# A change to a kernel

A Trainium2 kernel in Tile for eight cores. Each change is traced through the code before it is run; then its result is given, and at the end why.

## The inputs

From the reference program:

~~~python
kernel_name = 'mk_adj_preln_d2_adj_512_76e627'
~~~

The reference program's inputs, by name, type and shape, before any split over the cores:

~~~text
x: bfloat16 [4096, 512]
adj: bfloat16 [4096, 4096]
L0_gnn_W: bfloat16 [512, 512]
L1_gnn_weight: bfloat16 [512, 512]
L1_gnn_bias: bfloat16 [512]
L1_gnn_node_w: bfloat16 [512, 1]
L1_gnn_edge_w: bfloat16 [512, 512]
~~~

## The kernel

This version passes the check below.

~~~python
import contextlib
from concourse import bass, mybir, masks
AF = mybir.ActivationFunctionType
OP = mybir.AluOpType
AX = mybir.AxisListType
BF = mybir.dt.bfloat16
F32 = mybir.dt.float32
NB = 4
CLIP = 0.99999988079071044921875
ZMAX = 8.31776618957519531250
LNSET = "natural_log_exp_and_others"
def input_shard_spec():
    c = ("core_a", "core_b", "hbm")
    return {"x": (c, None), "adj": (c, None)}
def kernel(tc, ins, outs):
    nc = tc.nc
    x, adj, out = ins["x"], ins["adj"], outs[0]
    with (
        tc.sbuf_pool(name="st", bufs=1) as st,
        tc.sbuf_pool(name="wk", bufs=1) as wk,
        tc.sbuf_pool(name="ov", bufs=1) as ov,
        tc.psum_pool(name="ps", bufs=1) as ps,
    ):
        xs = st.tile([128, NB, 512], BF, name="xs")
        w0 = ov.tile([128, 4, 512], BF, name="w0", offset=20480)
        we = ov.tile([128, 4, 512], BF, name="we", offset=65792)
        w1 = ov.tile([128, 4, 512], BF, name="w1", offset=69888)
        nw = st.tile([128, 512], BF, name="nw")
        bi = st.tile([128, 512], BF, name="bi")
        ab = [st.tile([128, 8, NB, 128], BF, name="ab%d" % b) for b in range(NB)]
        idb = st.tile([128, 128], BF, name="idb")
        idf = st.tile([128, 128], F32, name="idf")
        onf = st.tile([128, 128], F32, name="onf")
        cst = st.tile([128, 2], F32, name="cst")
        heA = [st.tile([128, 8, 512], BF, name="heA%d" % b) for b in range(NB)]
        supA = [st.tile([128, 8, 514], BF, name="supA%d" % b) for b in range(NB)]
        at = [ov.tile([128, 32, 128], BF, name="at%d" % b, offset=b * 8192) for b in range(NB)]
        xA = [ov.tile([128, 8, 516], BF, name="xA%d" % k, offset=32768 + k * 8256) for k in range(NB)]
        wu = ov.tile([128, 512], BF, name="wu", offset=0)
        nc.vector.memset(wu[:], 1.0)
        for k in range(NB):
            nc.sync.dma_start(out=xs[:, k, :], in_=x[k * 128:(k + 1) * 128, :])
        nc.sync.dma_start(out=w0[:], in_=ins["L0_gnn_W"].rearrange("(k p) d -> p k d", p=128))
        def behind(dma, ins_):
            if ins_ is not None:
                tc.add_manual_dep(dma.ins, ins_.ins.name, mybir.DependencyInfo(mybir.DependencyClass.Sync, mybir.DependencyReason.DATA), reason="queue order")
        def load_adj(b, after=None):
            behind(nc.sync.dma_start(out=ab[b][:].rearrange("p r k c -> p (r k c)"), in_=adj[b * 128:(b + 1) * 128, :]), after)
        def load_rest(after):
            behind(nc.sync.dma_start(out=we[:], in_=ins["L1_gnn_edge_w"].rearrange("(k p) d -> p k d", p=128)), after)
            behind(nc.sync.dma_start(out=w1[:], in_=ins["L1_gnn_weight"].rearrange("(k p) d -> p k d", p=128)), after)
            behind(nc.sync.dma_start(out=nw[:], in_=ins["L1_gnn_node_w"][:, :].rearrange("d o -> o d").broadcast_to([128, 512])), after)
            behind(nc.sync.dma_start(out=bi[:], in_=ins["L1_gnn_bias"][:].unsqueeze(0).broadcast_to([128, 512])), after)
        load_adj(0)
        load_adj(1)
        load_adj(2)
        masks.make_identity(nc, idb[:])
        masks.make_identity(nc, idf[:])
        nc.vector.memset(onf[:], 1.0)
        nc.vector.memset(cst[:, 0:1], 1e-5)
        nc.vector.memset(cst[:, 1:2], 1.0)
        eps, one = cst[:, 0:1], cst[:, 1:2]
        nc.scalar.preload_act_table_set(LNSET)
        def small(name, n=1, bufs=2):
            return wk.tile([128, n], F32, name=name, tag=name, bufs=bufs)
        def tr_ps(name):
            return ps.tile([128, 1024], BF, name=name, tag="tr", bufs=2)
        def acc_ps(name):
            return ps.tile([128, 512], F32, name=name, tag="acc", bufs=4)
        def mm_ps(name):
            return ps.tile([128, 512], F32, name=name, tag="mm", bufs=2)
        shared = [t[:] for t in (*xA, *heA, *supA)]
        ET = mybir.EngineType
        with contextlib.ExitStack() as stk:
            stk.enter_context(tc.manual_schedule(engines={ET.PE, ET.DVE, ET.Activation}))
            ccs = stk.enter_context(contextlib.ExitStack())
            cc = ccs.enter_context(tc.collective(replica_groups=[list(range(8))], shared_outs=shared, sems=12))
            sx, sh, ss = (cc.sems[4 * i:4 * i + 4] for i in range(3))
            def gather(dst, src, sem, pat="R p f -> S p R f"):
                n = cc.remote_dma_broadcast_einops(dst, src, remote_sem=sem, repeat=pat)
                cc.wait_inc(sem, n, acquire=[dst])
            mv = small("mv", 2 * NB, 1)
            hh = small("hh", NB, 1)
            qq = small("qq", NB, 1)
            h0 = {}
            t0s = {}
            mxp = {}
            hs = []
            wp = mm_ps("wp")
            for i in range(9):
                nc.tensor.matmul(wp[:], wu[:, 0:128], wu[:], start=True, stop=True)
            def stat(k):
                s6 = small("s6", 6)
                nc.vector.bn_stats(s6[:], xs[:, k, :])
                nc.vector.bn_aggr(mv[:, 2 * k:2 * k + 2], s6[:])
            def relu0(k):
                h = wk.tile([128, 512], BF, name="h", tag="h", bufs=2)
                nc.vector.tensor_scalar(h[:], xs[:, k, :], mv[:, 2 * k:2 * k + 1], 0.0, op0=OP.subtract, op1=OP.max)
                tp = tr_ps("tpx")
                for d in range(4):
                    nc.tensor.transpose(tp[:, d * 128:(d + 1) * 128], h[:, d * 128:(d + 1) * 128], idb[:])
                h0[k], t0s[k] = h, tp
            def sqh(k):
                jk2 = wk.tile([128, 512], BF, name="jk2", tag="jk2", bufs=1)
                nc.scalar.activation(jk2[:], h0[k][:], AF.Square, accum_out=hh[:, k:k + 1])
            def mxk(k):
                hT = wk.tile([128, 512], BF, name="hT", tag="hT", bufs=2)
                nc.vector.tensor_copy(hT[:], t0s[k][:, 0:512])
                mp = acc_ps("mxp") if k < 2 else mm_ps("mxp")
                for d in range(4):
                    nc.tensor.matmul(mp[:], hT[:, d * 128:(d + 1) * 128], w0[:, d, :], start=d == 0, stop=d == 3)
                mxp[k] = mp
            def sqm(k):
                jk2 = wk.tile([128, 512], BF, name="jk2", tag="jk2", bufs=1)
                nc.scalar.activation(jk2[:], mxp[k][:], AF.Square, accum_out=qq[:, k:k + 1])
            sent = {}
            def scal(p):
                ks = slice(2 * p, 2 * p + 2)
                vv = mv[:].rearrange("p (k t) -> p k t", t=2)[:, ks, 1]
                lnv = small("lnv", 2)
                nc.scalar.activation(lnv[:], vv, AF.Ln, bias=eps)
                r2 = small("r2", 2)
                nc.scalar.activation(r2[:], lnv[:], AF.Exp, scale=-1.0)
                yield
                xn2 = small("xn2", 2)
                nc.vector.tensor_mul(xn2[:], hh[:, ks], r2[:])
                nc.vector.tensor_scalar_max(xn2[:], xn2[:], 1e-20)
                yield
                lx = small("lx", 2)
                nc.scalar.activation(lx[:], xn2[:], AF.Ln)
                cx = small("cx", 2)
                nc.scalar.activation(cx[:], lx[:], AF.Exp, scale=0.5)
                yield
                nc.vector.tensor_scalar_min(cx[:], cx[:], CLIP)
                yield
                l1 = small("l1", 2)
                l2 = small("l2", 2)
                nc.scalar.activation(l1[:], cx[:], AF.Ln, bias=one)
                nc.scalar.activation(l2[:], cx[:], AF.Ln, bias=one, scale=-1.0)
                yield
                ar = small("ar", 4)
                nc.vector.tensor_sub(ar[:, 0:2], l1[:], l2[:])
                nc.vector.tensor_sub(ar[:, 2:4], l2[:], l1[:])
                yield
                mn2 = small("mn2", 2)
                nz = small("nz", 2)
                nc.vector.tensor_mul(mn2[:], qq[:, ks], r2[:])
                nc.vector.tensor_scalar_max(mn2[:], mn2[:], 1e-20)
                nc.vector.tensor_scalar(nz[:], mn2[:], 1e-20, 0.5, op0=OP.is_gt, op1=OP.mult)
                lm = small("lm", 2)
                nc.scalar.activation(lm[:], mn2[:], AF.Ln)
                yield
                dl = small("dl", 4)
                nc.vector.tensor_sub(dl[:, 0:2], lm[:], lx[:])
                nc.vector.scalar_tensor_tensor(dl[:, 2:4], lm[:], -1.0, lnv[:], op0=OP.mult, op1=OP.subtract)
                yield
                rr = small("rr", 4)
                nc.scalar.activation(rr[:], dl[:], AF.Exp, scale=0.5)
                yield
                ag = small("ag", 4)
                nc.vector.tensor_mul(ag[:, 0:2], rr[:, 0:2], ar[:, 0:2])
                nc.vector.tensor_mul(ag[:, 2:4], rr[:, 0:2], ar[:, 2:4])
                nc.vector.tensor_mul(nz[:], nz[:], rr[:, 2:4])
                ee = small("ee", 4)
                nc.scalar.activation(ee[:], ag[:], AF.Exp)
                yield
                cf = small("cf", 2)
                gm = small("gm", 2)
                nc.vector.tensor_sub(cf[:], ee[:, 0:2], ee[:, 2:4])
                nc.vector.tensor_add(gm[:], ee[:, 0:2], ee[:, 2:4])
                nc.vector.tensor_mul(cf[:], cf[:], nz[:])
                nc.vector.tensor_scalar(gm[:], gm[:], 0.5, 1e-15 - 1.0, op0=OP.mult, op1=OP.max)
                sks = []
                for j in range(2):
                    k = 2 * p + j
                    sk = ov.tile([128, 516], BF, name="xsend%d" % k, offset=24576 + k * 1056)
                    nc.gpsimd.memset(sk[:, 258:260], 1.0)
                    sks.append(sk)
                    nc.scalar.mul(sk[:, 260:516], mxp[k][:, 256:512], cf[:, j:j + 1])
                    nc.vector.tensor_copy(sk[:, 256:257], gm[:, j:j + 1])
                    nc.vector.tensor_scalar_mul(sk[:, 0:256], mxp[k][:, 0:256], cf[:, j:j + 1])
                    sent[k] = nc.vector.tensor_sub(sk[:, 257:258], gm[:, j:j + 1], sk[:, 256:257])
                    gather(xA[k][:], sk[:], sx[k])
                    yield
            def trans(b, ks=range(NB), eng=None, tag="tr"):
                for k in ks:
                    tp = ps.tile([128, 1024], BF, name="tpa", tag=tag, bufs=2)
                    for r in range(8):
                        nc.tensor.transpose(tp[:, r * 128:(r + 1) * 128], ab[b][:, r, k, :], idb[:])
                    dst = at[b][:, k * 8:(k + 1) * 8, :].rearrange("p r c -> p (r c)")
                    if (k % 2 if eng is None else eng):
                        nc.scalar.copy(dst, tp[:])
                    else:
                        nc.vector.tensor_copy(dst, tp[:])
            def step(g, n=1):
                for _ in range(n):
                    while next(g, 1) == 0:
                        pass
            def both(ga, na, gb, nb):
                while na > 0 or nb > 0:
                    if na > 0:
                        na -= next(ga, 99) != 0
                    if nb > 0:
                        nb -= next(gb, 99) != 0
            stat(0)
            relu0(0)
            sqh(0)
            stat(1)
            relu0(1)
            sqh(1)
            mxk(0)
            g = scal(0)
            step(g)
            stat(2)
            mxk(1)
            step(g)
            step(g)
            sqm(0)
            step(g)
            step(g)
            sqm(1)
            relu0(2)
            step(g)
            step(g)
            step(g)
            mxk(2)
            step(g)
            step(g)
            step(g)
            step(g, 99)
            sqh(2)
            stat(3)
            relu0(3)
            trans(0, (0,), 1)
            sqh(3)
            mxk(3)
            trans(1, (0,), 0)
            trans(0, (1,), 1)
            g = scal(1)
            trans(1, (1,), 0)
            sqm(2)
            step(g)
            sqm(3)
            load_adj(3, sent[1])
            def blocks(dst, src):
                for p in range(4):
                    for a in range(4):
                        nc.sync.dma_start(out=dst[32 * a:32 * a + 32, p * 1024:(p + 1) * 1024], in_=src[32 * p:32 * p + 32, a * 1024:(a + 1) * 1024])
            def turn(dst, src, t0):
                nc.vector.transpose(dst[:].rearrange("p (a i t) -> p t a i", a=4, t=32)[:, t0:t0 + 8], src.rearrange("p (t a j) -> p t a j", t=8, a=4))
            a5 = {}
            def transd(b, q):
                if q == 0:
                    a5[b] = ov.tile([128, 4096], BF, name="a5_%d" % b, offset=73984 + 8192 * (b - 2))
                turn(a5[b], ab[b][:].rearrange("p r k c -> p (r k c)")[:, q * 1024:(q + 1) * 1024], 8 * q)
                if q == 3:
                    blocks(at[b][:].rearrange("p t c -> p (t c)"), a5[b])
            accs = {}
            def aggr(b, k):
                if k == 0:
                    accs[b] = tuple(ps.tile([128, 512], F32, name=n, tag="tr" if b == 2 else "acc", bufs=2 if b == 2 else 4) for n in ("accL", "accR"))
                aL, aR = accs[b]
                for r in range(8):
                    lw = at[b][:, k * 8 + r, :] if b < 2 else at[b][:].rearrange("p t c -> p (t c)").rearrange("p (c t) -> p t c", t=32)[:, r * 4 + k]
                    s, e = k + r == 0, k * 8 + r == 31
                    nc.tensor.matmul(aL[:, 0:259], lw, xA[k][:, r, 0:259], start=s, stop=e)
                    nc.tensor.matmul(aR[:, 0:256], lw, xA[k][:, r, 260:516], start=s, stop=e)
            nsc = [small("nsc%d" % b, 1, 1) for b in range(NB)]
            x2, heS, supS = {}, {}, {}
            def late(b):
                x2[b] = ov.tile([128, 512], F32, name="x2_%d" % b, offset=73984 + b * 2048)
                heS[b] = ov.tile([128, 512], BF, name="heS%d" % b, offset=82176 + b * 1024)
                supS[b] = ov.tile([128, 514], BF, name="supS%d" % b, offset=86272 + b * 1056)
            hts = {}
            def mida(b):
                aL, aR = accs[b]
                rs = wk.tile([128, 512], F32, name="rs", tag="rs", bufs=2)
                jk2 = wk.tile([128, 512], BF, name="jk2", tag="jk2", bufs=1)
                n2 = small("n2", 2)
                nc.scalar.activation(jk2[:, 0:256], aL[:, 0:256], AF.Square, accum_out=n2[:, 0:1])
                yield 0
                nc.scalar.activation(jk2[:, 256:512], aR[:, 0:256], AF.Square, accum_out=n2[:, 1:2])
                yield 0
                da = small("da", 3)
                pos = small("pos")
                sg = small("sg")
                rd = small("rd")
                rd2 = small("rd2")
                ha = small("ha")
                nc.vector.tensor_copy(da[:, 1:3], aL[:, 257:259])
                yield 0
                nc.vector.tensor_add(da[:, 0:1], aL[:, 256:257], da[:, 1:2])
                yield 0
                nc.vector.tensor_scalar(ha[:], da[:, 2:3], 0.0, 2.0, op0=OP.is_ge, op1=OP.mult)
                yield 0
                nc.vector.tensor_scalar(pos[:], da[:, 0:1], 0.0, 2.0, op0=OP.is_ge, op1=OP.mult)
                yield 0
                nc.vector.tensor_scalar_add(ha[:], ha[:], -1.0)
                yield 0
                nc.vector.tensor_scalar_add(pos[:], pos[:], -1.0)
                yield 0
                nc.vector.tensor_mul(sg[:], pos[:], ha[:])
                yield 0
                nc.vector.tensor_scalar(rd[:], da[:, 0:1], pos[:], 1e-10, op0=OP.mult, op1=OP.max)
                yield 0
                nc.vector.tensor_scalar(ha[:], da[:, 2:3], ha[:], 0.5, op0=OP.mult, op1=OP.mult)
                yield 0
                nc.vector.reciprocal(rd[:], rd[:])
                yield 0
                nc.scalar.activation(rs[:, 0:256], aL[:, 0:256], AF.Relu, scale=sg[:])
                yield 0
                nc.vector.tensor_scalar(rs[:, 256:512], aR[:, 0:256], sg[:], 0.0, op0=OP.mult, op1=OP.max)
                yield 0
                nc.vector.scalar_tensor_tensor(rd2[:], rd[:], -1.0, rd[:], op0=OP.mult, op1=OP.mult)
                yield 0
                yield 1
                pp = small("pp")
                q2 = small("q2", 2)
                sqr = small("sqr")
                nc.vector.tensor_scalar(sqr[:], n2[:, 0:1], n2[:, 1:2], rd2[:], op0=OP.add, op1=OP.mult)
                yield 0
                nc.vector.tensor_scalar(q2[:, 0:1], sqr[:], 1.0, 1e-10, op0=OP.add, op1=OP.max)
                yield 0
                nc.vector.tensor_scalar(q2[:, 1:2], sqr[:], -1.0, 1e-37, op0=OP.mult, op1=OP.max)
                yield 0
                yield 1
                lq = small("lq", 2)
                nc.scalar.activation(lq[:], q2[:], AF.Ln)
                yield 0
                sq = small("sq", 2)
                nc.scalar.activation(sq[:], lq[:], AF.Exp, scale=0.5)
                yield 0
                jk3 = wk.tile([128, 512], BF, name="jk2", tag="jk2", bufs=1)
                nc.scalar.activation(jk3[:], rs[:], AF.Square, accum_out=pp[:])
                yield 0
                yield 1
                f = small("f")
                nc.vector.tensor_scalar_add(f[:], sq[:, 0:1], 1.0)
                yield 0
                nc.vector.reciprocal(f[:], f[:])
                yield 0
                na = small("na")
                nc.vector.tensor_scalar(na[:], f[:], sq[:, 1:2], 1e-10, op0=OP.mult, op1=OP.max)
                yield 0
                c = small("c")
                nc.vector.tensor_scalar_min(c[:], na[:], CLIP)
                yield 0
                nc.vector.reciprocal(na[:], na[:])
                yield 0
                t1 = small("t1")
                nc.vector.tensor_scalar(t1[:], f[:], rd[:], na[:], op0=OP.mult, op1=OP.mult)
                yield 0
                yield 1
                la = small("la")
                lb = small("lb")
                nc.scalar.activation(la[:], c[:], AF.Ln, bias=one)
                yield 0
                nc.scalar.activation(lb[:], c[:], AF.Ln, bias=one, scale=-1.0)
                yield 0
                nc.vector.tensor_scalar_max(pp[:], pp[:], 1e-37)
                yield 0
                rp = small("rp")
                nc.scalar.activation(rp[:], pp[:], AF.Ln)
                yield 0
                nc.scalar.activation(rp[:], rp[:], AF.Exp, scale=0.5)
                yield 0
                yield 1
                z = small("z")
                nc.vector.tensor_scalar(z[:], la[:], lb[:], ha[:], op0=OP.subtract, op1=OP.mult)
                yield 0
                kz = small("kz", 2)
                nc.vector.tensor_scalar(kz[:, 0:1], z[:], ZMAX, t1[:], op0=OP.min, op1=OP.mult)
                yield 0
                un = small("un")
                nc.vector.tensor_scalar(un[:], kz[:, 0:1], rp[:], 1e-10, op0=OP.mult, op1=OP.max)
                yield 0
                nc.vector.tensor_scalar_mul(kz[:, 1:2], kz[:, 0:1], -1.0)
                yield 0
                yield 1
                ev = small("ev")
                nc.scalar.activation(ev[:], un[:], AF.Exp, scale=-2.0)
                yield 0
                yield 1
                dn = small("dn")
                nc.vector.scalar_tensor_tensor(dn[:], ev[:], 1.0, un[:], op0=OP.add, op1=OP.mult)
                yield 0
                nu = small("nu")
                nc.vector.tensor_scalar(nu[:], ev[:], kz[:, 1:2], kz[:, 0:1], op0=OP.mult, op1=OP.add)
                yield 0
                nc.vector.reciprocal(dn[:], dn[:])
                yield 0
                nc.vector.tensor_mul(nu[:], nu[:], dn[:])
                yield 0
                yield 1
                nc.vector.scalar_tensor_tensor(x2[b][:], rs[:], nu[:], xs[:, b, :], op0=OP.mult, op1=OP.add)
                yield 0
                s6 = small("s6", 6)
                nc.vector.bn_stats(s6[:], x2[b][:])
                yield 0
                m2 = small("m2", 2)
                nc.vector.bn_aggr(m2[:], s6[:])
                yield 0
                yield 1
                lv = small("lv")
                nc.scalar.activation(lv[:], m2[:, 1:2], AF.Ln, bias=eps)
                yield 0
                rsd = small("rsd")
                nc.scalar.activation(rsd[:], lv[:], AF.Exp, scale=-0.5)
                yield 0
                yield 1
                nmr = small("nmr")
                nc.vector.scalar_tensor_tensor(nmr[:], m2[:, 0:1], -1.0, rsd[:], op0=OP.mult, op1=OP.mult)
                yield 0
                h = wk.tile([128, 512], BF, name="h", tag="h", bufs=2)
                nc.scalar.activation(h[:], x2[b][:], AF.Relu, bias=nmr[:], scale=rsd[:])
                yield 0
                nc.gpsimd.tensor_tensor(x2[b][:], x2[b][:], bi[:], op=OP.add)
                yield 0
                hs.append(h)
            tps = {}
            def midt(b):
                tp = ps.tile([128, 1024], BF, name="tph", tag="mm", bufs=2)
                for d in range(4):
                    nc.tensor.transpose(tp[:, d * 128:(d + 1) * 128], hs[b][:, d * 128:(d + 1) * 128], idb[:])
                tps["t", b] = tp
            def midtc(b):
                hT = wk.tile([128, 512], BF, name="hT", tag="hT", bufs=2)
                nc.scalar.copy(hT[:], tps["t", b][:, 0:512])
                hts[b] = hT
            def midb(b):
                hT = hts[b]
                hp = mm_ps("hp")
                for m in range(4):
                    for d in range(4):
                        nc.tensor.matmul(hp[:, m * 128:(m + 1) * 128], we[:, d, m * 128:(m + 1) * 128], hT[:, d * 128:(d + 1) * 128], start=d == 0, stop=d == 3)
                tps["b", b] = hp
            def midbc(b):
                nc.scalar.copy(heS[b][:], tps["b", b][:])
                gather(heA[b][:], heS[b][:], sh[b])
            def nodew(b):
                jk = wk.tile([128, 512], BF, name="jk", tag="jk", bufs=1)
                nc.vector.tensor_tensor_reduce(jk[:], hs[b][:], nw[:], 1.0, 0.0, OP.mult, OP.add, accum_out=nsc[b][:])
                nc.vector.tensor_copy(supS[b][:, 512:513], nsc[b][:])
                nc.vector.tensor_sub(supS[b][:, 513:514], nsc[b][:], supS[b][:, 512:513])
            def midc(b):
                hT = hts[b]
                sp = mm_ps("sp")
                for d in range(4):
                    nc.tensor.matmul(sp[:], hT[:, d * 128:(d + 1) * 128], w1[:, d, :], start=d == 0, stop=d == 3)
                tps["c", b] = sp
            def midcc(b):
                nc.scalar.copy(supS[b][:, 0:512], tps["c", b][:])
                gather(supA[b][:], supS[b][:], ss[b])
            es = {}
            cm = [small("cm%d" % b, 8, 1) for b in range(NB)]
            mks = {}
            def mask(b, k):
                mk = ov.tile([128, 8, 128], BF, name="mk", tag="mk", bufs=3, offset=49152)
                nc.vector.tensor_scalar(mk[:], ab[b][:, :, k, :], 0.0, -9e15, op0=OP.is_le, op1=OP.mult)
                mks[b, k] = mk
            def edge(b, k, g=None, n=2):
                if (b, k) not in mks:
                    mask(b, k)
                mk = mks[b, k]
                es[b, k] = ov.tile([128, 1024], F32, name="es%d_%d" % (b, k), offset=(b % 3) * 16384 + k * 4096)
                for f in range(2):
                    ep = acc_ps("ep")
                    for m in range(4):
                        nc.tensor.matmul(ep[:], heS[b][:, m * 128:(m + 1) * 128], heA[k][:, 4 * f:4 * f + 4, m * 128:(m + 1) * 128], start=m == 0, stop=m == 3)
                    nc.vector.tensor_tensor_reduce(
                        es[b, k][:, f * 512:(f + 1) * 512], ep[:], mk[:, 4 * f:4 * f + 4, :].rearrange("p r c -> p (r c)"),
                        1.0, -3e38, OP.add, OP.max, accum_out=cm[b][:, 2 * k + f:2 * k + f + 1])
                    if g is not None:
                        step(g, n)
            natt = []
            def node():
                sa = small("sa", 32, 1)
                for k in range(NB):
                    nc.vector.tensor_add(sa[:, k * 8:(k + 1) * 8], supA[k][:, :, 512], supA[k][:, :, 513])
                m1 = small("m1", 1, 1)
                nc.vector.tensor_reduce(m1[:], sa[:], axis=AX.X, op=OP.max)
                yield
                tpm = mm_ps("tpm")
                nc.tensor.transpose(tpm[0:1, 0:128], m1[:], idf[:])
                g1 = small("g1", 1, 1)
                nc.vector.tensor_reduce(g1[0:1, :], tpm[0:1, 0:128], axis=AX.X, op=OP.max, negate=True)
                yield
                bp = mm_ps("bp")
                nc.tensor.matmul(bp[:, 0:1], onf[0:1, :], g1[0:1, :], start=True, stop=True)
                ng = small("ng", 1, 1)
                nc.vector.tensor_copy(ng[:], bp[:, 0:1])
                se = small("se", 1, 1)
                nc.scalar.activation(sa[:], sa[:], AF.Exp, bias=ng[:], accum_out=se[:])
                for b in range(NB):
                    a = small("natt%d" % b, 1, 1)
                    nc.scalar.activation(a[:], nsc[b][:], AF.Exp, bias=ng[:])
                    natt.append(a)
                yield
                tb = mm_ps("tb")
                nc.tensor.matmul(tb[:, 0:1], onf[:], se[:], start=True, stop=True)
                rt = small("rt", 1, 1)
                nc.vector.reciprocal(rt[:], tb[:, 0:1])
                for b in range(NB):
                    nc.vector.tensor_mul(natt[b][:], natt[b][:], rt[:])
                yield
            pvs = {}
            dss = {}
            nms = {}
            pts = {}
            ebs = {}
            def expo(b, k):
                if k == 0:
                    nms[b] = small("nm")
                    nc.vector.tensor_reduce(nms[b][:], cm[b][:], axis=AX.X, op=OP.max, negate=True)
                    dss[b] = small("ds", 4)
                eb = ov.tile([128, 8, 128], BF, name="eb", tag="eb", bufs=4, offset=55296)
                nc.scalar.activation(eb[:].rearrange("p r c -> p (r c)"), es[b, k][:], AF.Exp, bias=nms[b][:], accum_out=dss[b][:, k:k + 1])
                ebs[b, k] = eb
            def mula(b, k):
                eb = ebs[b, k]
                nc.vector.tensor_mul(eb[:], eb[:], ab[b][:, :, k, :])
            def tran(b, k):
                eb = ebs[b, k]
                tp = tr_ps("tpp")
                for r in range(8):
                    nc.tensor.transpose(tp[:, r * 128:(r + 1) * 128], eb[:, r, :], idb[:])
                pt = ov.tile([128, 1024], BF, name="pt", tag="pt", bufs=4, offset=65792)
                nc.vector.tensor_copy(pt[:], tp[:])
                pts[b, k] = pt
            p5, p6 = {}, {}
            def trand(b, k):
                if k == 0:
                    p5[b] = ov.tile([128, 4096], BF, name="p5_%d" % b, offset=16384 * (b - 1))
                    p6[b] = ov.tile([128, 4096], BF, name="p6_%d" % b, offset=16384 * (b - 1) + 8192)
                turn(p5[b], ebs[b, k][:].rearrange("p r c -> p (r c)"), 8 * k)
                if k == NB - 1:
                    blocks(p6[b], p5[b])
            dens = {}
            def fin(b, c0, c1, pv):
                n = c1 - c0
                ob = wk.tile([128, 512], BF, name="ob", tag="h", bufs=2)
                nc.vector.scalar_tensor_tensor(ob[:, 0:n], pv[:, 0:n], dens[b][:], x2[b][:, c0:c1], op0=OP.mult, op1=OP.add)
                dst = heA[b][:].rearrange("p r c -> p (r c)")[:, 8 * c0:8 * c1].rearrange("p (r c) -> p r c", r=8)
                i = so[b] if c0 == 0 else so[NB]
                m = cc2.remote_dma_broadcast_einops(dst, ob[:, 0:n], remote_sem=i, repeat="R p f -> S p R f")
                cc2.wait_inc(i, m, acquire=[dst])
                nc.sync.dma_start(out=out.rearrange("(r k p) d -> k p r d", p=128, k=NB)[b][:, :, c0:c1], in_=dst)
            def pvm(b, k, c0=0, c1=512):
                if k == 0:
                    pvs[b] = mm_ps("pv")
                pv = pvs[b]
                for r in range(8):
                    lw = pts[b, k][:, r * 128:(r + 1) * 128] if b < 2 else p6[b][:].rearrange("p (c t) -> p t c", t=32)[:, k * 8 + r]
                    nc.tensor.matmul(pv[:, 0:c1 - c0], lw, supA[k][:, r, c0:c1], start=k + r == 0, stop=k * 8 + r == 31)
                if k == NB - 1:
                    if c0 == 0:
                        den = small("den")
                        nc.vector.tensor_reduce(den[:], dss[b][:], axis=AX.X, op=OP.add)
                        nc.vector.reciprocal(den[:], den[:])
                        nc.vector.tensor_mul(den[:], den[:], natt[b][:])
                        dens[b] = den
                    fin(b, c0, c1, pv)
            def run(*gs):
                live = list(gs)
                while live:
                    live = [q for q in live if next(q, live) is not live]
            step(g, 99)
            load_rest(sent[3])
            aggr(0, 0)
            aggr(1, 0)
            trans(0, (2,), 0)
            trans(1, (2,), 1)
            aggr(0, 1)
            trans(0, (3,), 0)
            trans(1, (3,), 1)
            aggr(1, 1)
            for b in (2, 3):
                for q in range(4):
                    transd(b, q)
            for b in range(NB):
                late(b)
            aggr(0, 2)
            aggr(0, 3)
            g0 = mida(0)
            step(g0, 5)
            aggr(1, 2)
            aggr(1, 3)
            g1 = mida(1)
            both(g0, 99, g1, 6)
            for k in range(NB):
                aggr(2, k)
            g2 = mida(2)
            midt(0)
            step(g1)
            midtc(0)
            step(g1)
            nodew(0)
            aggr(3, 0)
            midb(0)
            both(g1, 2, g2, 2)
            midbc(0)
            both(g1, 99, g2, 2)
            aggr(3, 1)
            aggr(3, 2)
            midt(1)
            step(g2, 1)
            midtc(1)
            step(g2, 1)
            nodew(1)
            step(g2, 1)
            mask(0, 0)
            step(g2, 1)
            aggr(3, 3)
            midb(1)
            mask(1, 0)
            step(g2, 1)
            midbc(1)
            step(g2, 99)
            mask(0, 1)
            g3 = mida(3)
            midc(0)
            step(g3)
            midcc(0)
            step(g3)
            edge(0, 0)
            midt(2)
            step(g3)
            midtc(2)
            step(g3)
            edge(1, 0, g3, 1)
            midb(2)
            midc(1)
            midbc(2)
            step(g3)
            midcc(1)
            edge(0, 1, g3, 1)
            step(g3, 99)
            edge(1, 1)
            nodew(2)
            midc(2)
            midcc(2)
            edge(2, 0)
            midt(3)
            midtc(3)
            nodew(3)
            edge(2, 1)
            midb(3)
            midbc(3)
            midc(3)
            midcc(3)
            edge(0, 2)
            edge(1, 2)
            edge(2, 2)
            edge(0, 3)
            steps = [(b, k) for b in range(NB) for k in range(NB)]
            expo(0, 0)
            edge(1, 3)
            expo(0, 1)
            mula(0, 0)
            edge(2, 3)
            expo(0, 2)
            mula(0, 1)
            gn = node()
            step(gn)
            edge(3, 0)
            expo(0, 3)
            mula(0, 2)
            edge(3, 1)
            step(gn)
            mula(0, 3)
            edge(3, 2)
            step(gn)
            tran(0, 0)
            edge(3, 3)
            step(gn)
            ccs.close()
            cc2 = stk.enter_context(tc.collective(replica_groups=[list(range(8))], shared_outs=[t[:] for t in heA], sems=5))
            so = cc2.sems
            tran(0, 1)
            for n in range(8):
                if n < 6:
                    tran(*steps[n + 2])
                expo(*steps[n + 4])
                mula(*steps[n + 4])
                if n >= 4:
                    trand(*steps[n + 4])
                pvm(*steps[n])
            for n in range(12, 16):
                expo(*steps[n])
                mula(*steps[n])
                trand(*steps[n])
            for k in range(NB):
                pvm(2, k)
            for c0 in (0, 256):
                for k in range(NB):
                    pvm(3, k, c0, c0 + 256)
~~~

## The check

Each version is built for the chip and then run in the instruction-level simulator with its race detector on. The run must end, and the outputs must be finite and agree with the reference within bounds. A version can fail by a data race, a semaphore race, a deadlock, NaN or inf, wrong values, a read of memory that it has not written, or a refusal by the build. The simulator fills memory that was never written with NaN and refuses most reads of bytes that still belong to an earlier tile. Tile gives a tile its slot at its first write; tiles of one tag take their slots in the order in which the code first writes them, while other ready work may be reordered; a deadlock over slots is found when the kernel is built.

## Change 1, to the kernel above

~~~diff
--- before.py
+++ after.py
@@ -53,7 +53,6 @@
             behind(nc.sync.dma_start(out=bi[:], in_=ins["L1_gnn_bias"][:].unsqueeze(0).broadcast_to([128, 512])), after)
         load_adj(0)
         load_adj(1)
-        load_adj(2)
         masks.make_identity(nc, idb[:])
         masks.make_identity(nc, idf[:])
         nc.vector.memset(onf[:], 1.0)
@@ -228,24 +227,25 @@
             step(g)
             step(g)
             step(g, 99)
-            sqh(2)
+            load_adj(2, sent[1])
+            trans(0, (0,), 1)
+            trans(1, (0,), 0)
             stat(3)
             relu0(3)
-            trans(0, (0,), 1)
+            sqh(2)
+            mxk(3)
             sqh(3)
-            mxk(3)
-            trans(1, (0,), 0)
             trans(0, (1,), 1)
             g = scal(1)
+            step(g)
+            sqm(2)
             trans(1, (1,), 0)
-            sqm(2)
-            step(g)
             sqm(3)
             load_adj(3, sent[1])
             def blocks(dst, src):
                 for p in range(4):
                     for a in range(4):
-                        nc.sync.dma_start(out=dst[32 * a:32 * a + 32, p * 1024:(p + 1) * 1024], in_=src[32 * p:32 * p + 32, a * 1024:(a + 1) * 1024])
+                        (nc.sync if (p + a) % 2 else nc.gpsimd).dma_start(out=dst[32 * a:32 * a + 32, p * 1024:(p + 1) * 1024], in_=src[32 * p:32 * p + 32, a * 1024:(a + 1) * 1024])
             def turn(dst, src, t0):
                 nc.vector.transpose(dst[:].rearrange("p (a i t) -> p t a i", a=4, t=32)[:, t0:t0 + 8], src.rearrange("p (t a j) -> p t a j", t=8, a=4))
             a5 = {}
@@ -464,7 +464,7 @@
                 mk = mks[b, k]
                 es[b, k] = ov.tile([128, 1024], F32, name="es%d_%d" % (b, k), offset=(b % 3) * 16384 + k * 4096)
                 for f in range(2):
-                    ep = acc_ps("ep")
+                    ep = ps.tile([128, 512], F32, name="ep", tag="tr" if b == 1 and k < 2 else "acc", bufs=2 if b == 1 and k < 2 else 4)
                     for m in range(4):
                         nc.tensor.matmul(ep[:], heS[b][:, m * 128:(m + 1) * 128], heA[k][:, 4 * f:4 * f + 4, m * 128:(m + 1) * 128], start=m == 0, stop=m == 3)
                     nc.vector.tensor_tensor_reduce(
@@ -510,10 +510,10 @@
             ebs = {}
             def expo(b, k):
                 if k == 0:
-                    nms[b] = small("nm")
+                    nms[b] = small("nm", 1, 4)
                     nc.vector.tensor_reduce(nms[b][:], cm[b][:], axis=AX.X, op=OP.max, negate=True)
-                    dss[b] = small("ds", 4)
-                eb = ov.tile([128, 8, 128], BF, name="eb", tag="eb", bufs=4, offset=55296)
+                    dss[b] = small("ds", 4, 4)
+                eb = ov.tile([128, 8, 128], BF, name="eb", tag="eb", bufs=5, offset=55296)
                 nc.scalar.activation(eb[:].rearrange("p r c -> p (r c)"), es[b, k][:], AF.Exp, bias=nms[b][:], accum_out=dss[b][:, k:k + 1])
                 ebs[b, k] = eb
             def mula(b, k):
@@ -525,7 +525,7 @@
                 for r in range(8):
                     nc.tensor.transpose(tp[:, r * 128:(r + 1) * 128], eb[:, r, :], idb[:])
                 pt = ov.tile([128, 1024], BF, name="pt", tag="pt", bufs=4, offset=65792)
-                nc.vector.tensor_copy(pt[:], tp[:])
+                nc.scalar.copy(pt[:], tp[:])
                 pts[b, k] = pt
             p5, p6 = {}, {}
             def trand(b, k):
@@ -554,7 +554,7 @@
                     nc.tensor.matmul(pv[:, 0:c1 - c0], lw, supA[k][:, r, c0:c1], start=k + r == 0, stop=k * 8 + r == 31)
                 if k == NB - 1:
                     if c0 == 0:
-                        den = small("den")
+                        den = small("den", 1, 4)
                         nc.vector.tensor_reduce(den[:], dss[b][:], axis=AX.X, op=OP.add)
                         nc.vector.reciprocal(den[:], den[:])
                         nc.vector.tensor_mul(den[:], den[:], natt[b][:])
@@ -574,13 +574,14 @@
             trans(0, (3,), 0)
             trans(1, (3,), 1)
             aggr(1, 1)
-            for b in (2, 3):
-                for q in range(4):
-                    transd(b, q)
+            for q in range(4):
+                transd(2, q)
+            aggr(0, 2)
+            aggr(0, 3)
+            for q in range(4):
+                transd(3, q)
             for b in range(NB):
                 late(b)
-            aggr(0, 2)
-            aggr(0, 3)
             g0 = mida(0)
             step(g0, 5)
             aggr(1, 2)
@@ -663,34 +664,42 @@
             gn = node()
             step(gn)
             edge(3, 0)
+            tran(0, 0)
             expo(0, 3)
             mula(0, 2)
             edge(3, 1)
             step(gn)
+            tran(0, 1)
+            expo(1, 0)
             mula(0, 3)
             edge(3, 2)
             step(gn)
-            tran(0, 0)
+            tran(0, 2)
+            expo(1, 1)
+            mula(1, 0)
             edge(3, 3)
             step(gn)
             ccs.close()
             cc2 = stk.enter_context(tc.collective(replica_groups=[list(range(8))], shared_outs=[t[:] for t in heA], sems=5))
             so = cc2.sems
-            tran(0, 1)
-            for n in range(8):
-                if n < 6:
-                    tran(*steps[n + 2])
-                expo(*steps[n + 4])
-                mula(*steps[n + 4])
-                if n >= 4:
-                    trand(*steps[n + 4])
+            tran(0, 3)
+            expo(1, 2)
+            mula(1, 1)
+            for n in range(NB):
+                tran(1, n)
+                pvm(0, n)
+                expo(*steps[n + 7])
+                mula(*steps[n + 6])
+                if n >= 2:
+                    trand(*steps[n + 6])
+            for n in range(4, 10):
                 pvm(*steps[n])
-            for n in range(12, 16):
-                expo(*steps[n])
-                mula(*steps[n])
-                trand(*steps[n])
-            for k in range(NB):
-                pvm(2, k)
+                if n + 7 < 16:
+                    expo(*steps[n + 7])
+                mula(*steps[n + 6])
+                trand(*steps[n + 6])
+            pvm(2, 2)
+            pvm(2, 3)
             for c0 in (0, 256):
                 for k in range(NB):
                     pvm(3, k, c0, c0 + 256)
~~~

### Trace

1. Hunks in order.
 - `load_adj(2)` leaves the preamble and returns as `load_adj(2, sent[1])`, writing `ab[2]`.
 - `trans`, `sqh`, `mxk`, `sqm` and the first `step(g)` of `scal(1)` are reordered; tags "tr", "h", "mm", "jk2".
 - `blocks` alternates `nc.sync` and `nc.gpsimd`.
 - `ep` of `edge(1,0)` and `edge(1,1)` moves to tag "tr".
 - "nm", "ds" and "den" get 4 buffers, "eb" gets 5.
 - The `pt` copy moves from VectorE to ScalarE.
 - `transd(3)` moves behind `aggr(0,3)`.
 - The tail loop is rewritten: `tran`, `expo`, `mula`, `trand` and `pvm` shift against each other.

2. Late load. Does `sent[1]` exist at the call? `scal(0)` sets `sent[k]` for k = 0 and 1, and `step(g, 99)` exhausts it just before `load_adj(2, sent[1])`. The first reader of `ab[2]` is `transd(2, 0)`, much later, and Tile tracks that DMA write. The dependency target is a VectorE subtraction that needs no adj row. No circle arises.

3. Reordered head, tag "tr" (2 slots): tpx0, tpx1, tpx2, tpa(0,0), tpa(1,0), tpx3, tpa(0,1), tpa(1,1). tpx2 is read by `mxk(2)`, earlier in the code. tpx3 needs tpa(0,0) freed by the ScalarE copy, which stands before `relu0(3)`. tpa(0,1) needs tpa(1,0) and tpa(1,1) needs tpx3, read in `mxk(3)`. Each release precedes its reuse.

4. Tag "h": h2 sits in h0's place, and h3 needs h1, last read by `sqh(1)` and the tpx1 transposes. `sqh(2)` now follows `relu0(3)`, but h2 is not the tile displaced. `scal(1)` reads `mv` of 2 and 3 in its first step, after `stat(3)`; `hh` is filled by both `sqh` calls before `g` starts; `qq` is read in a later step, after both `sqm`. "mm" holds mxp2 and mxp3 until the scal(1) scaling. All values are produced before use.

5. `blocks` on two queues: sixteen pieces, eight each. Each moves [32, 1024] bf16 from SBUF to SBUF with partitions in dim 0, no cast and no transpose, which the Trainium skill allows on the gpsimd path. Destinations are disjoint: `a` picks 32 partitions and `p` 1024 columns. Could the readers overtake one queue? The readers `aggr(2, k)` and `pvm(2, k)` are tracked per write, so Tile waits on both queues' semaphores. Does the Pool queue block circularly behind a collective wait? The xA sends precede `blocks(2)`. The second-layer waits precede `blocks(p6[3])`, but those depend only on pvm(0,3) and pvm(1,3) of the cores, neither of which reads p6. No cycle is visible; which engine holds `wait_inc` is not printed.

6. `transd(3)` after `aggr(0,3)`: a5[3] covers 82176 to 90368. `late` tiles over it (heS, supS) are first written in `midbc(0)` and later. at[3] at 24576 lies over the xsend tiles; their sends are traced in `step(g, 99)`, so the slot waits for them. PE is not held by the `transd` turns on VectorE here: `aggr(0,2)` reads at[0] and xA[2]. The x2[0] write waits for the a5[2] DMA readers, which depend on nothing in `mida`.

7. `ep` in "tr": 512 fp32 is 2048 bytes, as is 1024 bf16, one bank. Banks remain 2 + 4 + 2 = 8. The previous holders are accL and accR of b = 2; their last reads (the Relu and its VectorE twin) lie in `mida(2)`, drained by `step(g2, 99)` before `edge(1, 0, g3, 1)`. `edge(1,1)` reuses the two after the reduce reads. `tran(0,0)` comes after. Each matmul group starts with start=True, so old bits do no harm.

8. Space. "eb": 5 × 2048 = 10240, 55296 + 10240 = 65536, below pt's 65792. The fifth slot lies over xA[3], finished with `aggr(3,3)`. Pools: st is 4096 + 2048 + 32768 + 256 + 1024 + 8 + 32768 + 32896 = 105864; ov reaches about 90468; large wk tiles 10240; together 206572. Against about 212,800 that leaves about 6,200. About 119 small slots at 32 bytes come to some 3900, and the six extra add 192, leaving over 2 KB.

9. "eb" rotation. Order (0,0)…(0,3),(1,0), then (1,1) reuses (0,0).
 - First: `expo(1,1)` follows `tran(0,0)`.
 - (1,2) and (1,3) need `tran(0,1)` and `tran(0,2)`, both before the loop.
 - n = 1: (2,0) needs `tran(0,3)`, before the loop.
 - n = 5: (3,0) needs (1,3), transposed at n = 3.
 - n = 8, last: (3,3) needs (2,2), turned at n = 4.

 `mula` precedes each consumer: `tran(1,2)` at n = 2 follows `mula(1,2)` of n = 0, and `trand(2,0)` follows `mula(2,0)` within n = 2. Coverage is complete: expo ends at steps[15] with n = 8, mula and trand end at (3,3) with n = 9, and pvm runs (0,0) to (2,1), then (2,2) and (2,3).

10. "pt" has 4 slots, and `tran(1, n)` stands before `pvm(0, n)`. Does the fifth pt deadlock? At n = 0 the ScalarE copy of (1,0) needs pt(0,0), last read by pvm(0,0), which comes later in the code. PE issues the transposes of (1,0) into "tr", then pvm(0,0), which needs only pt(0,0), supA[0] and an "mm" bank; none waits on that copy. The copy then runs. At n = 2 PE's tran(1,2) needs the "tr" slot freed by copy (1,0), which waits on pvm(0,0), already issued. At n = 3 tran(1,3) needs copy (1,1), hence pvm(0,1), issued at n = 1. ScalarE's `expo(1,3)` behind the copy holds nothing PE needs before pvm(0,0). The release depends on all readers, and each engine keeps its own order, so the graph is acyclic.

11. es and p5/p6. es(3,k) lies on es(0,k): `edge(3,3)` follows `expo(0,3)`, and each earlier edge(3,k) follows its expo. p5[2] at 16384 lies on es(1,0) and es(1,1), read before n = 2. p6[2] needs expo(1,3), at n = 0. p5[3] and p6[3] lie on es(2,*), finished at n = 4 against trand(3,0) at n = 6. pt lies on we and w1, last read in `midb(3)` and `midc(3)`, before `tran(0,0)`.

12. The moved `pt` copy is ScalarE reading PSUM bf16 and writing SBUF, which the Trainium skill permits. `dss[b]` and `nms[b]` each have their own slot. `fin` and its five semaphores are used in the old order, and `gn` still takes four steps before `ccs.close()`.

13. Weighing: no fault was found. The riskiest place is the pt reuse at n = 0, closed by `pvm(0, n)` being next on PE with no dependence on the blocked copy; next comes the Pool queue sharing in `blocks`. The forecast is a pass.

Verdict before the run: it passes the check (chance of passing: 70 in 100).

### Result

The version passed the check.

## Why change 1 passed

A near version deadlocked:

~~~text
concourse.bass_interp.DeadlockException: Deadlock detected!
Tile ds_1666 (needed by I-1668, InstActivation from kernel.py::517) is waiting for a slot of tag 'ds' (without tag= or offset=, a tile's tag is its name) of pool 'wk' (bufs=2); all of that tag's slots are held by ds_1429, ds_1536.
If the tiles on a line above must be live at the same time, raise bufs= for their tag or give some of them another tag.
Core 0, ins I-1680, InstTensorCopy from kernel.py::528 deadlocked waiting for instruction I-1668, InstActivation from kernel.py::517 to start in instruction I-1680
[cut]
~~~

From that version to this one:

~~~diff
--- before.py
+++ after.py
@@ -511,7 +511,7 @@
             def expo(b, k):
                 if k == 0:
-                    nms[b] = small("nm")
+                    nms[b] = small("nm", 1, 4)
                     nc.vector.tensor_reduce(nms[b][:], cm[b][:], axis=AX.X, op=OP.max, negate=True)
-                    dss[b] = small("ds", 4)
+                    dss[b] = small("ds", 4, 4)
                 eb = ov.tile([128, 8, 128], BF, name="eb", tag="eb", bufs=5, offset=55296)
                 nc.scalar.activation(eb[:].rearrange("p r c -> p (r c)"), es[b, k][:], AF.Exp, bias=nms[b][:], accum_out=dss[b][:, k:k + 1])
@@ -555,5 +555,5 @@
                 if k == NB - 1:
                     if c0 == 0:
-                        den = small("den")
+                        den = small("den", 1, 4)
                         nc.vector.tensor_reduce(den[:], dss[b][:], axis=AX.X, op=OP.add)
                         nc.vector.reciprocal(den[:], den[:])
~~~

The tail now runs exponentials well ahead of the sums that retire them. `expo(*steps[n + 7])` reaches `expo(2, 0)` at n = 1, while `dss[0]` is read only when `pvm(0, 3)` builds `den` at n = 3 and `dss[1]` only after `pvm(1, 3)`. Three `ds` tiles are then live. At n = 5 `expo(3, 0)` comes before `pvm(1, 3)` as well. `dss[b] = small("ds", 4, 4)` gives each b its own slot, so no `ds` write waits for a release.

The near version had `small("ds", 4)`, two slots. Its message says the third `ds` tile waits while two are held. The exponential that needs it, I-1668, keeps a copy from PSUM, I-1680, from starting. By the line numbers of the hunk that copy is `nc.scalar.copy(pt[:], tp[:])` of `tran`, likely of `tran(1, 2)`: ScalarE runs it after `expo(2, 0)`. The sum that frees `dss[0]` reads only `dss[0]`, but in the code it stands behind `mula(2, 0)`, also on VectorE, which needs what `expo(2, 0)` writes.

The rule, from the message, is that tiles live together need as many slots. The `nm` and `den` raises are in the same edit; the message blames only `ds`.

On a chip. No chip run of this version is shown, and a pass in the simulator leaves that open.

The trace in hindsight. Step 12 decided it, with "each have their own slot", but gives no liveness count: three `ds` tiles are live at n = 1.

Step 6 is false in "first written in `midbc(0)` and later": `nodew(0)` writes `supS[0][:, 512:513]`, at 87296 and so inside a5[3], before `midbc(0)`. It is also inexact in "their sends are traced in `step(g, 99)`": the send of `xsend0` is traced in the `step(g)` just before it. Neither makes a fault, since `nodew(0)` follows `transd(3, 3)` in the code and all four sends precede `blocks` into at[3].

Step 10's "each engine keeps its own order, so the graph is acyclic" omits the `ds` slots, on which the near version's cycle turned; with four it holds. Step 5 left the engine of `wait_inc` open: by default it holds none. The run settles the space and `blocks` doubts for the simulator.

To carry over. When a change in a Tile kernel moves a producer ahead of the consumer that retires its tiles, count for each small tag how many tiles are first written before the oldest one's last read, and compare with its bufs.
